# A change to a kernel

A Trainium2 kernel in raw Bass. Each change is traced through the code before it is run; then its result is given, and at the end why.

## The inputs

From the reference program:

~~~python
kernel_name = 'mk_seq_postln_d1_jaxref_r4_c45933'
_drawn_inputs = setup_inputs
def setup_inputs(seed: int=0):
    np.random.seed(seed)
    _w = jnp.asarray
    def _L0_attn_setup():
        import jax, jax.numpy as jnp
        import numpy as np
        K_FACTOR = 0.5
        key = jax.random.key(seed)
        k1, k2, k3, k4 = jax.random.split(key, 4)
        B, S, H, I = (1, 512, 1024, 2752)
        x = jax.random.normal(k1, (B, S, H), dtype=jnp.float32)
        w_gate = jax.random.normal(k2, (I, H), dtype=jnp.float32) * 0.02
        w_up = jax.random.normal(k3, (I, H), dtype=jnp.float32) * 0.02
        w_down = jax.random.normal(k4, (H, I), dtype=jnp.float32) * 0.02
        return {'x': x, 'w_gate': w_gate, 'w_up': w_up, 'w_down': w_down}
    _L0_attn_in = _L0_attn_setup()
    def _L0_ffn_setup():
        import jax, jax.numpy as jnp
        import numpy as np
        LORA_SCALING = 1.0 / 2.0
        def _qlora_linear(x, wq, A, B):
            w = jnp.tile(wq, (1, 4))
            base = x @ w.T
            lora = x @ A.T @ B.T
            return base + lora * LORA_SCALING
        key = jax.random.key(seed)
        ks = jax.random.split(key, 10)
        d, h, r = (1024, 2752, 2)
        return {'x': jax.random.normal(ks[0], (16, 1, d), dtype=jnp.float32), 'w1q': jax.random.normal(ks[1], (h, d // 4), dtype=jnp.float32) * 0.02, 'a1': jax.random.normal(ks[2], (r, d), dtype=jnp.float32) * 0.02, 'b1': jax.random.normal(ks[3], (h, r), dtype=jnp.float32) * 0.02, 'w3q': jax.random.normal(ks[4], (h, d // 4), dtype=jnp.float32) * 0.02, 'a3': jax.random.normal(ks[5], (r, d), dtype=jnp.float32) * 0.02, 'b3': jax.random.normal(ks[6], (h, r), dtype=jnp.float32) * 0.02, 'w2q': jax.random.normal(ks[7], (d, h // 4), dtype=jnp.float32) * 0.02, 'a2': jax.random.normal(ks[8], (r, h), dtype=jnp.float32) * 0.02, 'b2': jax.random.normal(ks[9], (d, r), dtype=jnp.float32) * 0.02}
    _L0_ffn_in = _L0_ffn_setup()
    _d = {'L0_attn_x': _L0_attn_in['x'], 'L0_attn_w_gate': _L0_attn_in['w_gate'], 'L0_attn_w_up': _L0_attn_in['w_up'], 'L0_attn_w_down': _L0_attn_in['w_down'], 'L0_ffn_w1q': _L0_ffn_in['w1q'], 'L0_ffn_a1': _L0_ffn_in['a1'], 'L0_ffn_b1': _L0_ffn_in['b1'], 'L0_ffn_w3q': _L0_ffn_in['w3q'], 'L0_ffn_a3': _L0_ffn_in['a3'], 'L0_ffn_b3': _L0_ffn_in['b3'], 'L0_ffn_w2q': _L0_ffn_in['w2q'], 'L0_ffn_a2': _L0_ffn_in['a2'], 'L0_ffn_b2': _L0_ffn_in['b2']}
    _x0 = _d['L0_attn_x']
    _d['L0_attn_x'] = jax.random.normal(jax.random.fold_in(jax.random.key(seed), 1), (2, 1024, 1024), dtype=_x0.dtype)
    del _x0
    return _d
def setup_inputs(seed=0):
    import zlib
    import numpy as np
    out = dict(_drawn_inputs(seed))
    spreads = {}
    factors = {'L0_ffn_a1': 8.0,
     'L0_ffn_b1': 8.0,
     'L0_ffn_a3': 8.0,
     'L0_ffn_b3': 8.0,
     'L0_ffn_a2': 8.0,
     'L0_ffn_b2': 8.0}
    for name, (base, spread) in spreads.items():
        noise = np.random.default_rng([zlib.crc32(name.encode()), seed]).standard_normal(out[name].shape)
        drawn = base * np.exp(spread * noise) if base else spread * noise
        out[name] = jnp.asarray(drawn.astype(out[name].dtype))
    for name, factor in factors.items():
        out[name] = (out[name] * factor).astype(out[name].dtype)
    return out
~~~

## The kernel

This version passes the check below. Parts that the changes do not touch are left out, as marked.

~~~python
from contextlib import ExitStack
import concourse.bass as bass
from concourse import mybir
F32 = mybir.dt.float32
F32R = mybir.dt.float32r
I8 = mybir.dt.int8
I32 = mybir.dt.int32
ALU = mybir.AluOpType
ACT = mybir.ActivationFunctionType
AX = mybir.AxisListType
P = 128
TOK, H, I = 2048, 1024, 2752
TB = 512
NB = TOK // TB
NT = TB // P
KH = H // P
CW = 512
WIDTHS = (CW, CW, CW, CW, 384, 320)
NJ = len(WIDTHS)
FIRST = [sum(WIDTHS[:j]) for j in range(NJ)]
assert sum(WIDTHS) == I
EW = 344
KEEP_FROM = I // 2
NC = -(-I // P)
TAIL = I - (NC - 1) * P
SQ = 32
GROUPS = P // SQ
RING = 5
SETS = [list(range(FIRST[j] // P, -(-(FIRST[j] + WIDTHS[j]) // P))) for j in range(NJ)]
ROUNDS = 6
BIG = 1.0e30
EPS = 1e-5
NG = NJ * KH
ND = 2 * NC
Y_ROWS = NT * H // TB
YC = NC - Y_ROWS
J_Y = next(j for j in range(NJ) if SETS[j][-1] >= YC)
J_ORDER = list(range(J_Y, NJ)) + list(range(J_Y - 1, -1, -1))
D_ORDER = [c for j in J_ORDER for c in SETS[j][::-1]]
Y_USED = 2 * (NC - SETS[J_Y][0])
assert TAIL == P // 2 and sorted(D_ORDER) == list(range(NC))
J_LAST = [J_Y - 1] + [j for j in J_ORDER if j != J_Y - 1]
D_LAST = [c for j in J_LAST for c in SETS[j][::-1]]
Y_USED_LAST = Y_USED + 2 * len(SETS[J_Y - 1])
XF_BANKS = ((4, 6, 5), (2, 3, 7), (5, 6, 7), (5, 6, 7))
XA = (0, 1, 0, 0)
FOLDED = [(0, 0), (0, 1), (1, 0), (1, 1), (0, 2), (1, 2), (2, 0), (2, 1), (2, 2), (3, 0), (3, 1), (3, 2)]
Q4 = 4
HQ = H // Q4
KQ = HQ // P
IQ = I // Q4
CQ = -(-IQ // P)
LASTQ = IQ - (CQ - 1) * P
PAIR = 2 * LASTQ
R = 2
LORA = 0.5
STEPS = (CQ - 1) * Q4 + Q4 // 2
IB = (CQ - 1) * Q4 * P + Q4 // 2 * PAIR
T2 = PAIR
# ... lines 60 to 72 stand in the diff
TOKENS_AT, TOKENS_LAST = (14, 15, 21, 24), (13, 14, 24, 28)
STORE_AT, STORE_LAST = (19, 22, 30, 31), (22, 25, 30, 35)
def sent_at(b, n):
    first = SENT_0 if b == 0 else [KH * (j + 2) - 1 for j in range(NJ)]
    at = [(j, n - f) for j, f in enumerate(first)]
    twos = {2: (0, 1), 3: (2, 3)}
    ones = {2: (0,), 3: (1,), 4: (2,), 5: (3,)}
    return [(j, k, (twos if b == 0 or j == NJ - 1 else ones).get(k, ())) for j, k in at if 0 <= k < GROUPS + 2]
def cast_at(b, n):
    first = CAST_0 if b == 0 else [KH * (j + 2) + (6 if j < NJ - 1 else 4) for j in range(NJ)]
    return [(j, n - f) for j, f in enumerate(first) if f <= n < f + NT]
def width(j):
    return WIDTHS[j]
# ... lines 86 to 92 stand in the diff
    return NG if b == 0 else gate_at(b) + NG + ND
def down_at(b):
    return gate_at(b + 1) + (NG if b < NB - 1 else 0)
LAST_D = down_at(NB - 1)
USED2 = LAST_D + ND
def rows_of(c):
    return P if c < CQ - 1 else PAIR
def rows2_of(c):
    return P if c < CQ - 1 else LR
def steps_of(c):
    return Q4 if c < CQ - 1 else Q4 // 2
def number(h, p, bb):
    return 2 * PAIRS * h + 2 * p + bb
def ends(p):
    return p % 2 == 1 or p == PAIRS - 1
def place(m):
    c = m // Q4
    return c, m - Q4 * c, rows_of(c)
class Steps:
    def __init__(self, eng, sem):
        self.eng, self.sem, self.base, self.n, self.outer = eng, sem, 0, 0, []
    def mark(self, ins):
        ins.then_inc(self.sem, 1)
        self.n += 1
        return self
    def done(self):
        self.eng.wait_ge(self.sem, self.base + self.n)
    def done_apart(self, passed):
        self.done()
        self.eng.sem_inc(passed, 1)
    def loop(self, i, per):
        self.outer.append((self.base, self.n))
        self.base, self.n = self.base + self.n + i * per, 0
    def end(self, per, count):
        assert self.n == per, (self.n, per)
        base, n = self.outer.pop()
        self.base, self.n = base, n + per * count
def program(nc, xT, xtok, wg, wu, wd, w13, w2, arow, a2, b1, b3, out):
    x1 = nc.dram_tensor("x1", (NB, P, NT, H), F32, kind="Internal").ap()
    folded = nc.dram_tensor("folded", (3, P, NT * HQ), F32, kind="Internal").ap()
    split13 = nc.dram_tensor("split13", (PAIRS, 2, 2, P, 512), F32, kind="Internal").ap()
    turning = nc.dram_tensor("turning", (NB, NJ, P, NT * CW), F32, kind="Internal").ap()
    with ExitStack() as ctx:
# ... lines 136 to 141 left out
        def sb(name, shape, dt, size, offset=None):
# ... lines 143 to 146 left out
            if offset is None:
                at["next"] = -(-(o + n) // 32) * 32
                assert at["next"] <= start + room, (name, at["next"] - start)
# ... lines 150 to 196 left out
        assert at["junkd"] + 4 * H <= at["ident"]
        junkx = sb("junkx", [P, H], I8, 1, offset=at["scr"] + 4 * H)
        assert at["scr"] + 5 * H <= at["mags"]
# ... lines 200 to 211 left out
        w2h = put("w2h", [P, CQ, H], F32R)
# ... lines 213 to 217 left out
        assert over["at"] <= at["hTh"]
        over["at"] = at["xTh"]
        w2l = put("w2l", [P, CQ, H], F32R)
        w2_in_place = sb("w2_in_place", [P, CQ, H], F32, 4, offset=at["w2l"])
        xa = put("xa", [P, 2, H], F32)
        assert over["at"] <= at["wh"]
# ... lines 224 to 228 left out
        assert over["at"] <= at["y"]
# ... lines 230 to 234 left out
        assert over["at"] <= at["xTh"]
# ... lines 236 to 238 left out
        assert over["at"] <= at["sgn"]
# ... lines 240 to 247 left out
        assert over["at"] <= at["ident"]
# ... lines 249 to 253 left out
        assert over["at"] <= at["ident"]
# ... lines 255 to 257 left out
        assert over["at"] <= at["mags"]
        halves = sb("halves", [P, H // 2], F32, 4, offset=at["rest"])
        def down_done(name, h):
            c = (at[name] - at[h]) // (TB * 4)
            assert c <= YC
# ... lines 263 to 271 left out
        w2_raw = [sem(f"w2_raw{i}") for i in range(NW2)]
        w2_hi, w2_lo = sem("w2_hi"), sem("w2_lo")
# ... lines 274 to 276 left out
        u_done, u_freed = sem("u_done"), sem("u_freed")
# ... lines 278 to 283 left out
        x_in, ve_ready, rstd_ready, nb_ready, norm_done, x1_out = (
            sem("x_in"), sem("ve_ready"), sem("rstd_ready"), sem("nb_ready"), sem("norm_done"), sem("x1_out"))
        small_in, b_zero, b_in, b_ready, sel_ready = (
            sem("small_in"), sem("b_zero"), sem("b_in"), sem("b_ready"), sem("sel_ready"))
        raw13_in, w13_out = [sem(f"raw13_in{i}") for i in range(2)], sem("w13_out")
# ... lines 289 to 301 left out
        passed_dve, passed_pool, passed_pe, passed_sp = (
            sem("passed_dve"), sem("passed_pool"), sem("passed_pe"), sem("passed_sp"))
# ... lines 304 to 306 left out
        FRONT, BACK = slice(0, NT - 1), slice(NT - 1, NT)
        def ring(n, cols=CW):
            return slice(n % RING * CW, n % RING * CW + cols)
        J_A = next(j for j in range(NJ) if FIRST[j] + width(j) > I - H)
        def in_chunk(j, t):
            o = NT * FIRST[j] + t * width(j)
            return slice(o, o + width(j))
        def cols(j):
            return slice(FIRST[j], FIRST[j] + width(j))
# ... lines 316 to 322 left out
            return h_part(h, j, g)[:, m * P:(m + 1) * P]
        @block.sync
        def _(sp):
            def load(n, src, cols):
                if n >= RING:
                    sp.wait_ge(pe_used, n - RING + 1)
                sp.sem_inc(passed_sp, 1)
                sp.dma_start(w_in_place[:, ring(n, cols)], src).then_inc(raw_in[n % RING], 16)
            def load_gu(w, base, i):
                load(base + i, w[i, :, 0:width(i // KH)], width(i // KH))
            def load_x(b, k):
                if b:
                    sp.wait_ge(pe_used, gate_at(b) - KH + k + 1)
                sp.sem_inc(passed_sp, 1)
                sp.dma_start(x_in_place[:, k, :], xT[b, :, k * TB:(k + 1) * TB]).then_inc(x_raw[k], 16)
            def send_squares(b, n):
                for j, k, back in sent_at(b, n):
                    o, m = SETS[j][0] * TB, len(SETS[j]) * P
                    bounce = turning[b, j, :, 0:GROUPS * m]
                    if k == 0:
                        sp.wait_ge(squares_done, NT * (NJ * b + j + 1))
                        sp.sem_inc(passed_sp, 1)
                        sp.dma_start(bounce, squares[:, o:o + GROUPS * m]).then_inc(t_out, 16)
                    if back:
                        sp.wait_ge(t_out, 16 * (NJ * b + j + 1))
                        sp.sem_inc(passed_sp, 1)
                        for a in back:
                            sp.dma_start(landed[SQ * a:SQ * (a + 1), o:o + GROUPS * m].rearrange("p (g m) -> p g m", g=GROUPS),
                                         bounce.rearrange("(g p) (a m) -> a p g m", g=GROUPS, a=GROUPS)[a])\
                                .then_inc(t_in[j % 2], 16)
            def load_a_row(b, c):
                sp.wait_ge(squares_done, NT * NJ * b)
                sp.sem_inc(passed_sp, 1)
                sp.dma_start(v[:, c, I - H:I], arow[:, c, :]).then_inc(a_in, 16)
            def load_tokens(b, t):
                n = NT * b + t
# ... lines 359 to 365 stand in the diff
                sp.sem_inc(passed_sp, 1)
                sp.dma_start(xt[n % 2][:, :], x1[b, :, t, :]).then_inc(xt_in[n % 2], 16)
            def store_folded(b, t):
                n = NT * b + t
                sp.wait_ge(tok_done, n + 1)
                sp.sem_inc(passed_sp, 1)
                sp.dma_start(folded[b, :, t * HQ:(t + 1) * HQ], xt[n % 2][:, 0:HQ]).then_inc(xf_out, 16)
            def tokens_at(b, i, a_at, store_at, load_at):
                if i in a_at:
                    load_a_row(b, a_at.index(i))
                if i in store_at:
                    store_folded(b - 2, store_at.index(i))
                if i in load_at:
                    load_tokens(b - 2, load_at.index(i))
            def load_gate(b):
                for i in range(NG):
                    load_gu(wg, gate_at(b), i)
                    if b >= 2:
                        tokens_at(b, i, A_AT, STORE_AT, TOKENS_AT)
                    if b == 1:
                        send_squares(0, i)
                    if b >= 2:
                        send_squares(b - 1, NG + i)
                    if b == 0 and i < KH // 2:
                        load_x(0, 2 * i)
                        load_x(0, 2 * i + 1)
                    if b and i < KH - 3:
                        load_x(b, i + 3)
            def load_up(b):
                for i in range(NG):
                    load_gu(wu, up_at(b), i)
                    if b:
                        send_squares(b, i)
                        for q, at_piece in splits(b):
# ... lines 400 to 412 stand in the diff
                sp.sem_inc(passed_sp, 1)
                sp.dma_start(raw13[q % 2][:, :], w13[q // 2, q % 2, :, :]).then_inc(raw13_in[q % 2], 16)
            def keep_split(q):
                sp.wait_ge(w13_lo, q + 1)
                sp.sem_inc(passed_sp, 1)
                sp.dma_start(split13[q // 2, q % 2, 0], hi13[q % 2][:, :].bitcast(F32)).then_inc(w13_out, 16)
                sp.dma_start(split13[q // 2, q % 2, 1], lo13[q % 2][:, :].bitcast(F32)).then_inc(w13_out, 16)
            def load_d(b, d):
                c, n = d_order(b)[d // 2], d % 2
                load(down_at(b) + d, wd[c * P:(c + 1) * P, n * 512:(n + 1) * 512], CW)
            def x_tiles(b):
                sp.wait_ge(pe_used, down_at(b) + (Y_USED if b < NB - 1 else Y_USED_LAST))
                sp.sem_inc(passed_sp, 1)
                sp.dma_start(y[:, :, :], xtok[b, :, :, :]).then_inc(x_in, 16)
            load_gate(0)
            load_up(0)
            for b in range(1, NB):
                load_gate(b)
                for d in range(ND):
                    load_d(b - 1, d)
                    if d == 28:
                        x_tiles(b - 1)
                load_up(b)
            def load_w2(d):
                rows = rows2_of(d // 2)
                sp.dma_start(w2_in_place[0:rows, d // 2, (d % 2) * 512:(d % 2 + 1) * 512],
                             w2[d // 2, 0:rows, (d % 2) * 512:(d % 2 + 1) * 512]).then_inc(w2_raw[d], 16)
            def load_small():
                sp.wait_ge(t_hi, NT * NJ * NB)
                sp.dma_start(a2raw[:, :, :], a2).then_inc(small_in, 16)
            def load_b(g, half):
                sp.wait_ge(b_zero, 1)
                for i, src in ((0, b1), (1, b3)):
                    r0 = UP * (2 * half + i) + R * g
                    sp.dma_start(braw[r0:r0 + R, :], src).then_inc(b_in, 16)
            def load_a_late(c):
# ... lines 449 to 464 left out
            def load_13(h, p):
                n = PAIRS * h + p
# ... lines 467 to 477 left out
            def load_y(b):
                if b % 2 == 0:
                    sp.wait_ge(uu_done, 4 * PAIRS * (b // 2 + 1))
# ... lines 481 to 492 left out
            for d in range(ND):
                load_d(NB - 1, d)
                send_squares(NB - 1, NG + d)
# ... lines 496 to 498 left out
                if 5 <= d < 5 + 2 * NW2 and d % 2:
# ... lines 500 to 510 left out
            for h in range(2):
                for p in range(2, PAIRS):
                    load_13(h, p)
                    if h == 0 and p == PAIRS - 2:
# ... lines 515 to 517 left out
                    if h and p == PAIRS - 2:
# ... lines 519 to 531 left out
        def _(pool):
# ... lines 533 to 540 left out
            def less(hi, lo, landed, done):
                nc.gpsimd.tensor_tensor(lo, landed, hi.bitcast(F32), ALU.subtract).then_inc(done, 1)
            def low(n, hi, lo, landed):
                pool.wait_ge(hi_done, n + 1)
                less(hi, lo, landed, lo_done)
# ... lines 546 to 548 left out
            def low_x(b, k):
                pool.wait_ge(x_hi, KH * b + k + 1)
                less(xTh[:, k, :], xTl[:, k, :], x_in_place[:, k, :], x_lo)
            def low_d(b, d):
                n = down_at(b) + d
                s = ring(n)
                if d_order(b)[d // 2] < NC - 1:
                    low(n, wh[:, s], wl[:, s], w_in_place[:, s])
                else:
                    pool.wait_ge(lo_done, n)
                    low(n, wh[TAIL:P, s], wh[TAIL:P, s], w_in_place[TAIL:P, s])
                    pool.wait_ge(lo_done, n + 1)
            def gate_times_up(j, t):
                w = w0[:, in_chunk(j, t)]
                pool.wait_ge(u0_copied, 4 * j + t + 1)
                nc.gpsimd.tensor_tensor(w, w, s0[:, in_chunk(j, t)], ALU.mult).then_inc(w0_ready, 1)
            def low_gate(b):
                for i in range(NG):
                    if b and i < KH:
                        low_x(b, i)
                    low_gu(gate_at(b), i)
                    if b == 1 and KH <= i < KH + 3 * NT:
                        gate_times_up(NJ - 3 + (i - KH) // NT, (i - KH) % NT)
            def low_split(q):
                pool.wait_ge(w13_hi, q + 1)
                less(hi13[q % 2][:, :], lo13[q % 2][:, :], raw13[q % 2][:, :], w13_lo)
            def inv_std(n, whole=slice(0, NT)):
                pool.wait_ge(ve_ready, n + 1)
                nc.gpsimd.tensor_tensor(rstd[:, whole], ve[:, whole], mhalf[:, whole], ALU.pow).then_inc(rstd_ready, 1)
            low_gate(0)
            for i in range(NG):
                low_gu(up_at(0), i)
                j, t = i // KH, i % KH - 3
                if 1 <= j < NJ - 2 and 0 <= t < NT:
                    gate_times_up(j - 1, t)
            for b in range(1, NB):
                low_gate(b)
                for d in range(ND):
                    low_d(b - 1, d)
# ... lines 588 to 604 stand in the diff
                nc.gpsimd.tensor_tensor(hql[bb][0:rows, c, :], fold[bb][0:rows, c, :], hqh[bb][0:rows, c, :].bitcast(F32),
                                        ALU.subtract).then_inc(ql_done, 1)
            def pairs(h):
                for p in range(PAIRS):
                    if p and ends(p - 1):
# ... lines 610 to 615 stand in the diff
            inv_std(NB)
            inv_std(NB + 1)
            pairs(1)
            inv_std(NB + 2)
            inv_std(2 * NB - 1, FRONT)
            inv_std(2 * NB, BACK)
        @block.scalar
        def _(act):
            st = Steps(act, act_s)
            def high(landed, count, hi, piece):
                act.wait_ge(landed, count)
                nc.scalar.copy(hi, piece).then_inc(hi_done, 1)
            def high_ring(n, cols):
                high(raw_in[n % RING], 16 * (n // RING + 1), wh[:, ring(n, cols)], w_in_place[:, ring(n, cols)])
            def high_gu(base, i):
                high_ring(base + i, width(i // KH))
            def high_d(b, d):
                high_ring(down_at(b) + d, CW)
            def high_x(b, k):
                act.wait_ge(x_raw[k], 16 * b + 16)
                nc.scalar.copy(xTh[:, k, :], x_in_place[:, k, :]).then_inc(x_hi, 1)
            def evac(b, j):
                if b >= 2 and j == J_A:
                    act.wait_ge(tok_done, NT * (b - 1))
                for t in range(NT):
                    if t < NT - 1:
                        act.wait_ge(g_done, 3 * NJ * b + 3 * j + t + 1)
                    else:
                        act.wait_ge(pe_used, gate_at(b) + KH * (j + 1))
                    if b == 1:
                        act.wait_ge(u_freed, 8 + 4 * j + t + 1)
                    dst = s0[:, in_chunk(j, t)] if b == 0 else v[:, t, cols(j)]
                    nc.scalar.activation(dst, banks[2 * t + j % 2][:, 0:width(j)], ACT.Silu).then_inc(g_freed, 1)
            def gate(b):
                for j in range(NJ):
                    for i in range(KH):
                        if j == 0:
                            high_x(b, i)
                        high_gu(gate_at(b), KH * j + i)
                        if i == 2 and j:
                            evac(b, j - 1)
                        if b >= 2:
                            turned(b - 1, NG + KH * j + i)
            def search(b, piece, behind):
                for r in range(ROUNDS):
                    act.wait_ge(probe, ROUNDS * b + r + 1)
                    for t in (2, 3):
                        for h in range(2):
                            st.done()
                            ins = nc.scalar.activation(junka[:, :], v[:, t, h * (I // 2):(h + 1) * (I // 2)], ACT.Sign,
                                                       bias=negt[:, t:t + 1], accum_out=ssum[:, t - 2, h:h + 1])
                            st.mark(ins)
                            if t == 2 or h == 0:
                                piece()
                    st.done()
                    act.sem_inc(signs, 1)
                    for _ in range(behind[r]):
                        piece()
            def turned(b, n):
                for j, g in cast_at(b, n):
                    if g == 0:
                        act.wait_ge(t_in[j % 2], 16 * GROUPS * (NJ // 2 * b + j // 2 + 1))
                    nc.scalar.copy(h_part(hTh, j, g), h_part(landed, j, g)).then_inc(t_hi, 1)
            def up(b):
                for j in range(NJ):
                    for i in range(KH):
# ... lines 682 to 688 stand in the diff
            def high_split(q):
                act.wait_ge(raw13_in[q % 2], 16 * (q // 2 + 1))
                nc.scalar.copy(hi13[q % 2][:, :], raw13[q % 2][:, :]).then_inc(w13_hi, 1)
            def norm(b, i):
                if i == 0:
                    act.wait_ge(nb_ready, b + 1)
                if i < NT:
                    norm_tile(i, y[:, i, :])
                if 0 <= i - 2 < NT:
                    send_tile(b, i - 2, y[:, i - 2, :], x1[b, :, i - 2, :], x1_out)
            def norm_tile(t, whole):
                nc.scalar.activation(whole, whole, ACT.Identity, scale=rstd[:, t:t + 1],
                                     bias=nbias[:, t:t + 1]).then_inc(norm_done, 1)
            def send_tile(n, t, whole, dst, sent):
                act.wait_ge(norm_done, NT * n + t + 1)
                act.dma_start(dst, whole).then_inc(sent, 16)
            def norm_x1(b, t):
                norm_tile(t, y[:, t, :])
                send_tile(b, t, y[:, t, :], x1[b, :, t, :], x1_out)
            def norm_out(b, t):
                norm_tile(t, y_tile(b, t))
                send_tile(NB + b, t, y_tile(b, t), out[b, :, t, :], out_done)
            def copy_u(j):
                for t in range(NT):
                    if t < NT - 1:
                        act.wait_ge(u_done, 3 * j + t + 1)
                    else:
                        act.wait_ge(pe_used, up_at(0) + KH * (j + 1))
                    nc.scalar.copy(w0[:, in_chunk(j, t)], banks[2 * t + j % 2][:, 0:width(j)]).then_inc(u0_copied, 1)
            def up_0(i):
                high_gu(up_at(0), i)
                if i % KH == 2 and i >= KH:
                    copy_u(i // KH - 1)
            gate(0)
            for i in range(3):
                up_0(i)
# ... lines 725 to 727 left out
            ahead = iter(range(RING, NG))
# ... lines 729 to 742 left out
            def down_then_up(b):
                for d in range(3):
                    high_d(b - 1, d)
                    if b == 1:
                        turned(0, NG + d)
                evac(b, NJ - 1)
                high_d(b - 1, 3)
                ahead = iter(range(4, ND))
# ... lines 751 to 759 left out
            for d in range(ND):
                high_d(NB - 1, d)
                turned(NB - 1, NG + d)
# ... lines 763 to 766 left out
                if d >= ND - NW2 - 2 and d < ND - 2:
                    e = d - (ND - NW2 - 2)
                    c, sl, rows = e // 2, slice((e % 2) * 512, (e % 2 + 1) * 512), rows2_of(e // 2)
                    act.wait_ge(w2_raw[e], 16)
                    nc.scalar.copy(w2h[0:rows, c, sl], w2_in_place[0:rows, c, sl]).then_inc(w2_hi, 1)
# ... lines 772 to 786 left out
            def high_q(h, c, bb):
                rows = rows_of(c)
                act.wait_ge(f_done, FOLDS * h + 2 * c + bb + 1)
                nc.scalar.copy(hqh[bb][0:rows, c, :], fold[bb][0:rows, c, :]).then_inc(qh_done, 1)
            def pairs(h):
                for p in range(PAIRS):
                    rows = rows_of(p // 2)
                    for bb in range(2):
# ... lines 795 to 803 left out
                        nc.scalar.activation(sg[0:rows, :, :], psum[0:rows, 4 * (s % 2):4 * (s % 2) + 2, :], ACT.Silu)\
# ... lines 805 to 847 left out
        def _(dve):
# ... lines 849 to 853 left out
            dve.sem_inc(u_freed, 8)
# ... lines 855 to 972 left out
            def exact():
# ... lines 974 to 1020 left out
                assert es.n == EXACT
            def take_down(b1, n):
                dve.wait_ge(x_in, 16 * (b1 + 1))
                for t in range(NT):
                    if t < NT - 1:
                        dve.wait_ge(d_done, 6 * b1 + 3 * n + t + 1)
                    else:
                        dve.wait_ge(pe_used, down_at(b1) + ND - 1 + n)
# ... lines 1029 to 1031 left out
            def norm_sums(n, tile, tiles=range(NT), whole=slice(0, NT)):
# ... lines 1033 to 1037 left out
                if tiles[-1] == whole.stop - 1:
# ... lines 1039 to 1042 left out
                    V.tensor_scalar(ve[:, whole], mv[:, whole, 1], EPS, None, ALU.add).then_inc(ve_ready, 1)
            def norm_bias(n, whole=slice(0, NT)):
# ... lines 1045 to 1055 left out
            def take_up(b):
                masked(b, 0)
                for j in range(NJ):
                    for t in range(NT):
# ... lines 1060 to 1065 left out
                        V.tensor_tensor(s, banks[2 * t + j % 2][:, 0:width(j)], s, ALU.mult).then_inc(u_freed, 1)
# ... lines 1067 to 1073 left out
            def turn(b, j):
# ... lines 1075 to 1079 left out
                for t in range(NT):
                    dve.wait_ge(u_freed, 8 + 4 * NJ * b + 4 * j + t + 1)
                    src = w0[:, in_chunk(j, t)] if b == 0 else v[:, t, cols(j)]
                    full, tt = width(j) // P, slice(SQ * t, SQ * (t + 1))
# ... lines 1084 to 1098 left out
            def mask_w0(j):
                for t in range(NT):
                    w = w0[:, in_chunk(j, t)]
                    dve.wait_ge(w0_ready, 4 * j + t + 1)
                    V.scalar_tensor_tensor(out=w, in0=v[:, t, cols(j)], scalar=tc[:, 0, t:t + 1], in1=w,
                                           op0=ALU.is_ge, op1=ALU.mult).then_inc(u_freed, 1)
# ... lines 1105 to 1207 left out
            def pair(h, p, bb):
                s, c, rows = number(h, p, bb), p // 2, rows_of(p // 2)
# ... lines 1210 to 1212 left out
                V.tensor_tensor(h2[0:rows, :, :], psum[0:rows, 4 * (s % 2) + 2:4 * (s % 2) + 4, :], sg[0:rows, :, :], ALU.mult)\
                    .then_inc(h_done, 1)
                dve.wait_ge(h_done, s + 1)
                total = fold[bb][0:rows, c, :]
                if p % 2 == 0:
                    ins = V.tensor_tensor(total, h2[0:rows, 0, :], h2[0:rows, 1, :], ALU.add)
                else:
                    step(V.tensor_tensor(total, total, h2[0:rows, 0, :], ALU.add))
                    st.done()
                    ins = V.tensor_tensor(total, total, h2[0:rows, 1, :], ALU.add)
# ... lines 1223 to 1226 left out
                for i in range(2):
                    for r in range(R):
                        w, part = a2raw[0:rows, 2 * p + i, r:r + 1], acc[0:rows, bb, r, :]
                        if p == i == 0:
                            step(V.tensor_scalar(part, h2[0:rows, i, :], w, None, ALU.mult))
                        else:
                            step(V.scalar_tensor_tensor(out=part, in0=h2[0:rows, i, :], scalar=w, in1=part,
# ... lines 1234 to 1244 left out
            def take_out(b, t):
                if b == 1:
                    dve.wait_ge(y1_in[t], 16)
                elif t == 0:
                    dve.wait_ge(y_in[b % 2], 16 if b == 3 else 32 * (b // 2 + 1))
                for n in range(2):
                    dve.wait_ge(e_done, 2 * NT * b + 2 * t + n + 1)
                    s = y_tile(b, t)[:, n * 512:(n + 1) * 512]
                    V.tensor_tensor(s, banks[2 * (t % 2) + n][:, :], s, ALU.add).then_inc(e_evac, 1)
            def pairs(h):
                for p in range(PAIRS):
                    for bb in range(2):
                        pair(h, p, bb)
                        if p == PAIRS - 1:
                            sums_done()
            def second(b):
                low_rank_h(b)
                last = b == NB - 1
                if b == 0:
                    for k in range(KQ):
                        low_xf(2, k)
                    low_rank_x(2)
                    norm_sums(NB - 1, lambda t: y[:, t, :], [0, 1])
                    take_out(0, 0)
                    norm_sums(NB - 1, lambda t: y[:, t, :], [2, 3])
                    take_out(0, 1)
                    norm_bias(NB - 1)
                    step(V.memset(rep2[:, :, :], 0.0))
                    st.done()
                    dve.sem_inc(rep_zero, 1)
                def sums(t):
                    dve.wait_ge(e_evac, 2 * NT * b + 2 * (t + 1))
                    n = NB + b + (last and t == NT - 1)
                    norm_sums(n, lambda t: y_tile(b, t), [t], slice(0, NT) if not last else FRONT if t < NT - 1 else BACK)
                if b == 0:
                    sums(0)
                    sums(1)
                    take_out(0, 2)
                    sums(2)
                    late_folds(0)
                    late_dots(0)
                    take_out(0, 3)
                    sums(3)
                    late_folds(1)
                    norm_bias(NB)
                    late_dots(1)
                elif b == 1:
                    take_out(1, 0)
                    late_folds(2)
                    late_dots(2)
                    take_out(1, 1)
                    late_folds(3)
                    late_dots(3)
# ... lines 1298 to 1308 stand in the diff
                    for t in range(NT):
                        take_out(b, t)
                        sums(t)
                        if last and t == NT - 2:
                            norm_bias(NB + b, FRONT)
                    norm_bias(NB + b + last, BACK if last else slice(0, NT))
            for b in range(2):
                for k in range(KQ):
                    low_xf(b, k)
            for b in range(2):
                low_rank_x(b)
            for h in range(2):
                pairs(h)
                second(2 * h)
                second(2 * h + 1)
        @block.tensor
        def _(pe):
            pe.wait_ge(consts, 2)
            def three(dst, ah, al, bh, bl, start, stop):
                nc.tensor.matmul(dst, ah, bh, start=start, stop=False)
                nc.tensor.matmul(dst, ah, bl, start=False, stop=False)
                return nc.tensor.matmul(dst, al, bh, start=False, stop=stop)
            def chunk(b, base, j, done, first_waits, takes_x=False):
                for i in range(KH):
                    n = base + KH * j + i
                    pe.wait_ge(lo_done, n + 1)
                    if takes_x:
                        pe.wait_ge(x_lo, KH * b + i + 1)
                    w = ring(n, width(j))
                    for t in range(NT):
                        if i == 0:
                            first_waits(t)
                        tt = slice(t * P, (t + 1) * P)
                        ins = three(banks[2 * t + j % 2][:, 0:width(j)], xTh[:, i, tt], xTl[:, i, tt], wh[:, w],
                                    wl[:, w], i == 0, i == KH - 1)
                        if i == KH - 1 and t < NT - 1:
                            ins.then_inc(done, 1)
                    ins.then_inc(pe_used, 1)
            def silu_taken(b, n):
                pe.wait_ge(g_freed, 4 * NJ * (b + 1) + n)
                pe.sem_inc(passed_pe, 1)
            def copied(n):
                pe.wait_ge(u0_copied, n)
            def taken_up(b, n):
                pe.wait_ge(u_freed, 8 + 4 * NJ * b + n)
                pe.sem_inc(passed_pe, 1)
# ... lines 1355 to 1373 left out
            def up(b):
                def waits(j, t):
                    if j < 2:
                        pe.wait_ge(d_evac, 8 * (b - 1) + 4 * j + t + 1)
                        pe.sem_inc(passed_pe, 1)
                    pe.wait_ge(u_freed, 4 * NJ * b + 4 * j + t + 1)
                for j in range(NJ):
                    chunk(b, up_at(b), j, u_done, lambda t: waits(j, t))
            def down(b, bank_waits):
                for d in range(ND):
# ... lines 1384 to 1386 left out
                    if n == 0 and j is not None:
                        pe.wait_ge(t_lo, NT * (NJ * b + j + 1))
                        pe.sem_inc(passed_pe, 1)
                    w = ring(down_at(b) + d)
                    for t in range(NT):
# ... lines 1392 to 1394 left out
                        dst, first, last = banks[2 * t + n][:, :], d < 2, d >= ND - 2
# ... lines 1396 to 1415 left out
            def turn_folded(b, k):
# ... lines 1417 to 1419 left out
                elif b == 2:
                    pe.wait_ge(h_done, 2 * PAIRS)
# ... lines 1422 to 1425 left out
                pe.sem_inc(passed_pe, 1)
# ... lines 1427 to 1439 left out
            def low_rank_terms(h, p, bb, first):
                s, rows = number(h, p, bb), rows_of(p // 2)
                for i in range(2):
                    mm = slice((2 * p + i) * P, (2 * p + i) * P + rows) if p < PAIRS - 1 else \
                        slice(2 * p * P + i * rows, 2 * p * P + (i + 1) * rows)
                    for w, done in enumerate((gg_done, uu_done)):
                        p0 = QUAD[2 * i + w]
                        ins = nc.tensor.matmul(banks[4 * (s % 2) + 2 * w + i][0:rows, :], b13[p0:p0 + 3 * R, mm],
# ... lines 1448 to 1450 left out
            def pair(h, p, bb):
                s, c, rows, n = number(h, p, bb), p // 2, rows_of(p // 2), PAIRS * h + p
                if p == 0 and h == 0:
# ... lines 1454 to 1458 left out
                    pe.sem_inc(passed_pe, 1)
                elif p == 0:
# ... lines 1461 to 1465 left out
                    pe.sem_inc(passed_pe, 1)
                    if bb:
                        pe.wait_ge(t2_ready, 2)
                    pe.sem_inc(passed_pe, 1)
                first = p > 0 and bb == 1
                if first:
                    pe.wait_ge(s_done, s - 1)
                    pe.wait_ge(h_done, s - 1)
                    pe.sem_inc(passed_pe, 1)
                    low_rank_terms(h, p, bb, True)
                xh, xl = xsh[:, bb, :, :], xsl[:, bb, :, :]
                for w in range(2):
                    if bb == 0:
                        pe.wait_ge(w13_in[n % 2][w], 32 * (n // 2 + 1))
                        pe.sem_inc(passed_pe, 1)
                    if p and not first:
                        pe.wait_ge((s_done, h_done)[w], s - 1)
                        pe.sem_inc(passed_pe, 1)
                    for i in range(2):
                        if h and p == bb == 0:
                            pe.wait_ge(e_evac, 4 * NT - 3 + 2 * w + i)
                            pe.sem_inc(passed_pe, 1)
                        if h and p == 0 and bb == w == i == 1:
                            pe.wait_ge(l_ready, 4)
                            pe.sem_inc(passed_pe, 1)
                        if h == p == bb == i == 0 and w == 1:
                            pe.wait_ge(xs0_ready, 2 * KQ)
                            pe.sem_inc(passed_pe, 1)
                        dst = banks[4 * (s % 2) + 2 * w + i][0:rows, :]
                        for k in range(KQ):
                            mm = slice(k * 256 + i * P, k * 256 + i * P + rows)
# ... lines 1497 to 1500 left out
                if h == p == bb == 0:
                    pe.wait_ge(l_ready, 1)
                    pe.sem_inc(passed_pe, 1)
                if not first:
                    low_rank_terms(h, p, bb, False)
            def low_rank_h(b):
                pe.wait_ge(acc_ready, b + 1)
                pe.sem_inc(passed_pe, 1)
                if b % 2 == 0:
                    pe.wait_ge(s_done, number(b // 2, PAIRS - 1, 1) + 1)
                else:
                    pe.wait_ge(t2_ready, b)
                pe.sem_inc(passed_pe, 1)
# ... lines 1514 to 1516 left out
            def down_2(b):
                h, bb = b // 2, b % 2
                def bank_waits(t):
                    if bb == 0 and t < 2:
                        pe.wait_ge(h_done, number(h, PAIRS - 1, 0) + 1)
                    else:
                        pe.wait_ge(e_evac, 2 * (NT * b + t - 1))
                    pe.sem_inc(passed_pe, 1)
                def product(t, n, c):
                    rows, w, tt = rows2_of(c), slice(n * 512, (n + 1) * 512), slice(t * P, (t + 1) * P)
                    ins = three(banks[2 * (t % 2) + n][:, :], hqh[bb][0:rows, c, tt], hql[bb][0:rows, c, tt], w2h[0:rows, c, w],
                                w2l[0:rows, c, w], c == 0, c == CQ - 1)
                    if c == CQ - 1:
                        ins.then_inc(e_done, 1)
                def all_but_last(t, n):
                    for c in range(CQ - 1):
                        product(t, n, c)
                bank_waits(0)
                pe.wait_ge(ql_done, FOLDS * h + 2 * (CQ - 1) + bb)
                pe.sem_inc(passed_pe, 1)
                all_but_last(0, 0)
                all_but_last(0, 1)
                low_rank_h(b)
                if b == 0:
                    for k in range(KQ + 1):
                        turn_folded(2, k)
                bank_waits(1)
                all_but_last(1, 0)
                pe.wait_ge(ql_done, FOLDS * h + 2 * (CQ - 1) + bb + 1)
                pe.wait_ge(t2_ready, b + 1)
                pe.sem_inc(passed_pe, 1)
                product(0, 0, CQ - 1)
                product(0, 1, CQ - 1)
                product(1, 0, CQ - 1)
                all_but_last(1, 1)
                product(1, 1, CQ - 1)
                for t in range(2, NT):
                    bank_waits(t)
                    all_but_last(t, 0)
                    product(t, 0, CQ - 1)
                    all_but_last(t, 1)
                    product(t, 1, CQ - 1)
                if b == 1:
                    for k in range(KQ + 1):
                        turn_folded(3, k)
            for b, k in FOLDED[:6]:
# ... lines 1563 to 1573 stand in the diff
           L0_ffn_a3, L0_ffn_b3, L0_ffn_w2q, L0_ffn_a2, L0_ffn_b2):
    import numpy as np
    import concourse.bacc as bacc
    from concourse.bass_utils import run_bass_kernel_spmd as run
    x = np.asarray(L0_attn_x).reshape(TOK, H)
    def turned(a):
        return np.ascontiguousarray(np.asarray(a).T)
    xT = np.ascontiguousarray(x.reshape(NB, TB, KH, P).transpose(0, 3, 2, 1)).reshape(NB, P, KH * TB)
    xtok = np.ascontiguousarray(x.reshape(NB, NT, GROUPS, SQ, H).transpose(0, 1, 3, 2, 4)).reshape(NB, P, NT, H)
    def by_piece(w):
        w = np.asarray(w).T.reshape(KH, P, I)
        out = np.zeros((NG, P, CW), w.dtype)
        for j in range(NJ):
            out[KH * j:KH * (j + 1), :, :width(j)] = w[:, :, FIRST[j]:FIRST[j] + width(j)]
        return out
    def by_step(a):
        rest = a.shape[1:]
        a = a.reshape(Q4, IQ, *rest)
        out = np.zeros((CQ, Q4, P, *rest), a.dtype)
        out[:CQ - 1] = a[:, :(CQ - 1) * P].reshape(Q4, CQ - 1, P, *rest).swapaxes(0, 1)
        flat = out[CQ - 1].reshape(Q4 * P, *rest)
        for q in range(Q4):
            at = q * LASTQ
            flat[at:at + LASTQ] = a[q, (CQ - 1) * P:]
        return out.reshape(CQ, Q4 * P, *rest)
    w13 = np.stack([by_step(np.asarray(w).reshape(I, KQ, P)) for w in (L0_ffn_w1q, L0_ffn_w3q)])
    w13 = w13.transpose(1, 0, 3, 4, 2)
    pieces = np.zeros((PAIRS, 2, P, KQ, 2, P), w13.dtype)
    for m in range(STEPS):
        c, q, rows = place(m)
        pieces[m // 2, :, :, :, m % 2, :rows] = w13[c, :, :, :, q * rows:(q + 1) * rows].transpose(0, 2, 1, 3)
    def low_b(b):
        return np.ascontiguousarray(by_step(np.asarray(b)).reshape(CQ * Q4 * P, R)[:IB].T)
    a2 = by_step(turned(L0_ffn_a2))
    a2p = np.zeros((P, STEPS, R), a2.dtype)
    for m in range(STEPS):
        c, q, rows = place(m)
        a2p[:rows, m] = a2[c, q * rows:(q + 1) * rows]
# ... lines 1612 to 1619 left out
    arrays = {"in_xT": xT, "in_xtok": xtok, "in_wg": by_piece(L0_attn_w_gate), "in_wu": by_piece(L0_attn_w_up),
              "in_wd": np.concatenate([turned(L0_attn_w_down), turned(L0_attn_w_down)[I - TAIL:]]), "in_w13": pieces.reshape(PAIRS, 2, P, KQ * 2 * P), "in_w2": w2,
# ... lines 1622 to 1630 left out
~~~

## The check

Each version is built for the chip and then run in the instruction-level simulator with its race detector on. The run must end, and the outputs must be finite and agree with the reference within bounds. A version can fail by a data race, a semaphore race, a deadlock, NaN or inf, wrong values, a read of memory that it has not written, or a refusal by the build. The simulator fills memory that was never written with NaN and refuses most reads of bytes that still belong to an earlier tile. The race detector takes semaphore waits and drains, with what follows from them, as order. Queue order serves between TensorE's matmuls and transposes, except in the row-tile case below; on another engine it does not order a compute instruction's write after an earlier compute instruction's read, whatever the distance. It also counts as data races, when nothing orders them, two engines on one PSUM bank and 32-partition quadrant, reads included; two matmuls from different row tiles of one tiling mode into one bank and quadrant; and two Pool instructions in which different Q7 cores both read or both write the same 16 partitions, the cores being counted from each operand's start partition. A wait on an engine's compute instruction covers its earlier compute instructions. Most reads of SBUF or PSUM bytes last written under another tensor's name are refused, padding included.

## Change 1, to the kernel above

~~~diff
--- before.py
+++ after.py
@@ -60,13 +60,15 @@
 LR = T2 + R
 assert T2 % 32 == 0 and LR <= P
 NW2 = 2 * CQ
+W2_AT = 2
 UP = 32
 QUAD = (0, UP, 2 * UP, 3 * UP)
 LX = QUAD[-1] + 3 * R
 PAIRS = STEPS // 2
 FOLDS = 2 * CQ
-SPLIT_AT, SPLITS = 14, 8
-assert SPLIT_AT + 4 * SPLITS < NG and (NB - 1) * SPLITS >= 2 * PAIRS
+SPLIT_AT = 11
+SPLITS = (0, 0, 7, 14, 2 * PAIRS)
+assert SPLIT_AT + 4 * (SPLITS[NB] - SPLITS[NB - 1]) < NG
 SENT_0 = (16, 20, 24, 32, 36, 43)
 CAST_0 = (21, 25, 29, 37, 41, 47)
 A_AT, A_LAST = (8, 11, 12, 13), (6, 8, 10, 12)
@@ -86,7 +88,7 @@
 def d_order(b):
     return D_ORDER if b < NB - 1 else D_LAST
 def splits(b):
-    return [(q, SPLIT_AT + 4 * (q - SPLITS * (b - 1))) for q in range(2 * PAIRS) if q // SPLITS == b - 1]
+    return [(q, SPLIT_AT + 4 * (q - SPLITS[b])) for q in range(SPLITS[b], SPLITS[b + 1])]
 def gate_at(b):
     return 0 if b == 0 else 2 * NG + (2 * NG + ND) * (b - 1)
 def up_at(b):
@@ -359,7 +361,7 @@
                 sp.wait_ge(x1_out, 16 * NT * (b + 1))
                 if t == 0:
                     sp.sem_inc(passed_sp, 1)
-                    sp.wait_ge(w13_out, 32 * min(SPLITS * (b + 1), 2 * PAIRS))
+                    sp.wait_ge(w13_out, 32 * SPLITS[b + 2])
                 if n >= 2:
                     sp.sem_inc(passed_sp, 1)
                     sp.wait_ge(xf_out, 16 * (n - 1))
@@ -400,13 +402,13 @@
                             if i == at_piece:
                                 load_split(b, q)
                         for q, at_piece in splits(b):
-                            if i == at_piece + 4:
+                            if i == at_piece + 6:
                                 keep_split(q)
                     if b < NB - 1 and i >= NG - 3:
                         load_x(b + 1, i - (NG - 3))
             def load_split(b, q):
-                if q % SPLITS == 0:
-                    sp.wait_ge(u_freed, 8 + 4 * NJ * b + 1)
+                if q in SPLITS:
+                    sp.wait_ge(ve_ready, b)
                     sp.sem_inc(passed_sp, 1)
                 if q >= 2:
                     sp.wait_ge(w13_out, 32 * (q - 1))
@@ -588,17 +590,16 @@
                 for i in range(NG):
                     low_gu(up_at(b), i)
                     for q, at_piece in splits(b):
-                        if i == at_piece + 2:
+                        if i == at_piece + 1:
                             low_split(q)
                     if i == KH - 1:
                         inv_std(b - 1)
             for d in range(ND):
                 low_d(NB - 1, d)
-                if d >= ND - NW2:
-                    e = d - (ND - NW2)
-                    c, sl, rows = e // 2, slice((e % 2) * 512, (e % 2 + 1) * 512), rows2_of(e // 2)
-                    pool.wait_ge(w2_hi, e + 1)
-                    less(w2h[0:rows, c, sl], w2l[0:rows, c, sl], w2_in_place[0:rows, c, sl], w2_lo)
+            def low_w2(e):
+                c, sl, rows = e // 2, slice((e % 2) * 512, (e % 2 + 1) * 512), rows2_of(e // 2)
+                pool.wait_ge(w2_hi, e + 1)
+                less(w2h[0:rows, c, sl], w2l[0:rows, c, sl], w2_in_place[0:rows, c, sl], w2_lo)
             def low_q(h, c, bb):
                 rows = rows_of(c)
                 pool.wait_ge(qh_done, FOLDS * h + 2 * c + bb + 1)
@@ -610,6 +611,9 @@
                         low_q(h, (p - 1) // 2, 1)
                     if ends(p):
                         low_q(h, p // 2, 0)
+                    if h == 0 and W2_AT <= p < W2_AT + CQ:
+                        low_w2(2 * (p - W2_AT))
+                        low_w2(2 * (p - W2_AT) + 1)
                 low_q(h, CQ - 1, 1)
             pairs(0)
             inv_std(NB - 1)
@@ -682,7 +686,7 @@
                         high_gu(up_at(b), KH * j + i)
                         turned(b, KH * j + i)
                         for q, at_piece in splits(b):
-                            if KH * j + i == at_piece + 2:
+                            if KH * j + i == at_piece + 1:
                                 high_split(q)
                         if j == 2:
                             norm(b - 1, i)
@@ -1298,11 +1302,11 @@
                     sums(0)
                     take_out(1, 2)
                     sums(1)
-                    sums(2)
+                    take_out(1, 3)
                     for k in range(KQ):
                         low_xf(3, k)
                     low_rank_x(3)
-                    take_out(1, 3)
+                    sums(2)
                     sums(3)
                     norm_bias(NB + 1)
                 else:
@@ -1563,11 +1567,13 @@
                 turn_folded(b, k)
             pe.wait_ge(b_ready, 2)
             pe.wait_ge(sel_ready, R)
-            pe.wait_ge(w2_lo, NW2)
             for h in range(2):
                 for p in range(PAIRS):
                     for bb in range(2):
                         pair(h, p, bb)
+                if h == 0:
+                    pe.wait_ge(w2_lo, NW2)
+                    pe.sem_inc(passed_pe, 1)
                 for bb in range(2):
                     down_2(2 * h + bb)
 def kernel(L0_attn_x, L0_attn_w_gate, L0_attn_w_up, L0_attn_w_down, L0_ffn_w1q, L0_ffn_a1, L0_ffn_b1, L0_ffn_w3q,
~~~

### Trace

1. The diff, in order.
 - Constants: adds `W2_AT = 2`; `SPLIT_AT` 14 to 11; `SPLITS` 8 becomes `(0, 0, 7, 14, 2 * PAIRS)`; the assert is rewritten.
 - `splits(b)`: ranges come from the tuple.
 - `load_tokens`: its `w13_out` count changes.
 - `load_up`: `keep_split` moves from +4 to +6.
 - `load_split`: first-of-block wait changes from `u_freed` to `ve_ready`.
 - Pool: `low_split` moves from +2 to +1; the `w2` low parts move out of the last down loop into `pairs(0)`.
 - ACT: `high_split` moves from +2 to +1.
 - DVE `second(1)`: `take_out(1, 3)` moves up and `sums(2)` moves down.
 - PE: the wait `w2_lo >= NW2` moves from before the pairs to before `down_2` of h = 0.

2. Constants. IQ = 688, CQ = 6, LASTQ = 48, PAIR = 96, STEPS = 22, PAIRS = 11, NW2 = 12, LR = 98, NG = 48. The assert gives 11 + 4 * 8 = 43 < 48. `splits(1)` is q 0..6 at i = 11..35, `splits(2)` is 7..13 at 11..35, and `splits(3)` is 14..21 at 11..39. All 22 pieces occur once. The last keep is at 39 + 6 = 45, inside the loop, so none is dropped. `splits(0)` is empty.

3. `load_split(q)` waits `w13_out >= 32 * (q - 1)`. Could increments of keep q-1 help meet that count while keep q-2 is unfinished? Within a block, with the load at a, keep q-2 is issued at a - 8 + 6 = a - 2 and keep q-1 at a + 2. At the wait exactly q - 1 keeps are issued, 32 each, so the full count means all landed. For q = 2 (i = 19), keep 0 was issued at i = 17 and the wait is 32.

4. Block boundaries. At q = 7 the wait is 192 while 7 keeps (224) are issued. Read alone, partial increments of keep 6 could fill in for keep 5. But SP has already run `load_tokens(0, 0)` in `load_gate(2)`, which waits 32 * `SPLITS[2]` = 224, everything issued by then. At q = 14, `load_tokens(1, 0)` waited 32 * 14 = 448, again everything issued. For b = 2 the count is 32 * 22. The ambiguity closes, and none of these waits exceeds what has been issued.

5. Reuse of the two slots. `load_split(q)` overwrites `raw13[q % 2]`. Keep q-2 waited `w13_lo >= q - 1`, so Pool's read of that slot is over, and Pool had waited for ACT through `w13_hi`. `hi13` and `lo13` are overwritten only after the `w13_out` wait covering both stores. ACT's count `16 * (q // 2 + 1)` stays right, q being consecutive across blocks: q = 7 waits 64 on slot 1, after loads 1, 3, 5, 7.

6. Progress with the earlier offsets. ACT at i = 12 casts piece 12 and then needs split 0, which SP issues at i = 11 before ring piece 12. Pool at 12 follows ACT. SP's keep at 17 has at most required `pe_used` through piece 12, which Pool lowers before `low_split(0)`. No cycle follows from these offsets. The last split, at 39, is handled by ACT and Pool at 40 and kept at 45.

7. `sp.wait_ge(ve_ready, b)` at i = 11. Is that count reached without ring piece 12? `norm_sums(b - 1)` gives it. Pool runs `inv_std(b - 1)` at i = 7, which waits `ve_ready >= b` before lowering piece 8, so `ve_ready` cannot depend on piece 8 or later. SP at piece 11 has itself waited until piece 6 is used, and 7 is already loaded. `take_down` needs `x_in`, issued at d = 28 earlier on SP. The wait finishes, and DVE alone raises `ve_ready`, one per block here, so no mixed increments meet it.

8. Does `ve_ready` protect the same bytes as `u_freed >= 8 + 4 * NJ * b + 1`? The old wait was met by the first DVE multiply in `take_up(b)`, after `masked(b, 0)`. The new one is met after the sums over block b-1, which follow `take_down(b - 1)` and so a finished down product. The tokens work was already waited for by SP through `tok_done` in `store_folded`. For b = 1, `w0` was turned and multiplied by PE before `take_down(0)` could end, and `s0` was read by Pool before `mask_w0`. The placement of `raw13`, and whether the exact search or `masked` scratch shares its bytes after the sums, stands in omitted lines. This stays the open risk, with no printed conflict.

9. Moved `low_w2(e)`. For h = 0 and p = 2..7 it runs e = 0..11, all 12, and 2 + 6 <= 11. It waits `w2_hi >= e + 1`; ACT still makes all twelve casts in its last down loop, which needs nothing from Pool's w2 work. `w2_in_place` is the address of `w2l`, so the subtraction is elementwise in place over identical extents, as before. Rows are 128, and 98 for c = 5, all starting at partition 0, so each Q7 core keeps to its own 16 partitions. Operands are SBUF and legal for Pool; the Trainium skill's PSUM page bars only PSUM from it.

10. Readers of `w2l` and the removed PE wait. The printed readers are in `product` inside `down_2`, and PE now waits `w2_lo >= 12` before the first `down_2`. The h = 1 pass comes later. Did the earlier position guard anything in the pairs? Pair matmuls read `xsh`, `xsl`, the w13 pieces and `b13`, with waits on `xs0_ready`, `w13_in`, `l_ready` and on banks; the Pool w2 work touches no PSUM. Pool's ring work was already covered by `lo_done` in the last down. Some bank waits are among omitted lines.

11. Could that wait hang? Pool's `low_q` calls between the w2 pieces need `qh_done`, from ACT following `f_done` of the pairs. PE does all pairs of h = 0 before waiting. Pool at p = 7 needs folds that those pairs supply. No cycle.

12. `second(1)`. `take_out(1, 3)` waits `e_done` 15 and 16. PE's `bank_waits(3)` needs `e_evac >= 12`, given by `take_out(1, 1)`, so tile 3 is produced. PE then runs `turn_folded(3, k)` after the products, and `low_xf(3, k)` follows. Before, DVE did `low_xf(3)` while tile 3 waited, so PE could not have depended on the opposite order. `pair(1, 0, 0)` waits 13..16 on `e_evac`, now reached sooner. `sums(2)` needs 14, and `sums(3)` still ends the group and raises `ve_ready` once. `sums(2)` next to `sums(3)` has the shape of `sums(0)` next to `sums(1)` for b = 0. The load behind `y1_in[3]` is in omitted lines; no printed wait ties it to the moved work.

13. Weighing. Counts, slots and progress close. The riskiest new access is the first `raw13` load of each block after `ve_ready >= b`; the printed line ordering it is that wait, after `take_down` and the sums, with possible scratch overlap unseen. If it fails, a data race there is likeliest. The expected result is that the version passes.

Verdict before the run: it passes the check (chance of passing: 77 in 100).

### Result

The version passed the check. It also gave the right result on a Trainium2 chip.

## Why change 1 passed

A near version deadlocked:

~~~text
DeadlockException: Deadlock detected!
simulate(): machine quiescent with 18 timeline(s) still parked — deadlock:
  core 0 I-10134: parked on SemWait { wait: SyncWait { sync_type: semaphore, id: 171, ant_name: Some("uu_done"), wait_mode: sem_ge_imm, wait_value: Some(2), wait_reg: None }, receive_overhead_ns: 11 }
  core 0 I-18789: parked on SemWait { wait: SyncWait { sync_type: semaphore, id: 132, ant_name: Some("w2_lo"), wait_mode: sem_ge_imm, wait_value: Some(12), wait_reg: None }, receive_overhead_ns: 12 }
[cut]
~~~

From that version to this one:

~~~diff
--- before.py
+++ after.py
@@ -1568,9 +1568,11 @@
             pe.wait_ge(b_ready, 2)
             pe.wait_ge(sel_ready, R)
-            pe.wait_ge(w2_lo, NW2)
             for h in range(2):
                 for p in range(PAIRS):
                     for bb in range(2):
                         pair(h, p, bb)
+                if h == 0:
+                    pe.wait_ge(w2_lo, NW2)
+                    pe.sem_inc(passed_pe, 1)
                 for bb in range(2):
                     down_2(2 * h + bb)
~~~

The easiest place to break is the order between PE and Pool. Pool's `low_w2` calls now stand inside `pairs(0)`: `W2_AT = 2` puts the first behind `low_q(0, 0, 1)`, which waits `qh_done >= 2`. ACT raises `qh_done` only after `f_done`, and the folds rest on PE's pair matmuls.

The near version kept `pe.wait_ge(w2_lo, NW2)` before the pair loop. PE would then wait for 12 low parts that Pool cannot start until PE has run pairs. The message fits: one instruction is parked on `w2_lo` at 12, likely PE's wait, and another on `uu_done` at 2, likely DVE waiting for `low_rank_terms`, which PE never reached.

This version puts the wait under `if h == 0:` after the pairs and before `down_2`. By then PE has issued all 22 calls of `pair` for h = 0. Pool's last pieces, at p = 7, need folds only up to c = 3. The only printed readers of `w2l` are in `product`, so the later wait still orders every such read after all twelve writes.

The rule comes from the code and the message: a wait must not precede the work that its own increments depend on.

The trace in hindsight. Steps 10 and 11 decided it: the printed readers of `w2l` come after the moved wait, and PE supplies every fold that Pool needs before it. Step 11 covers the very cycle that the near version fell into.

Step 8 left open whether `raw13` shares bytes with the exact search or `masked` scratch, and rested there on left-out lines; the check found no race under `ve_ready >= b`. Step 10 left some bank waits unseen and step 12 the load behind `y1_in[3]`; the check found no fault in either. The right result on the chip is a separate fact and shows only that run.

To carry over. When one engine's work moves behind steps that depend on a second engine, check that the second engine's wait for that work comes after everything it must supply for those steps, and still before the first reader.
